# A change to a kernel

A Trainium2 kernel in raw Bass. Each change is traced through the code before it is run; then its result is given, and at the end why.

## The inputs

From the reference program:

~~~python
kernel_name = 'mk_seq_preln_d1_jaxref_r8_078685'
_drawn_inputs = setup_inputs
def setup_inputs(seed: int=0):
    np.random.seed(seed)
    _w = jnp.asarray
    def _L0_attn_setup():
        import jax, jax.numpy as jnp
        import numpy as np
        E = 128
        H = 16
        D = E // H
        WIN = 32
        STRIDE = 128
        G = 1
        B = 2
        L = 4097
        key = jax.random.key(seed)
        ks = jax.random.split(key, 9)
        s = 0.02
        return {'hidden_states': jax.random.normal(ks[0], (B, L, E), jnp.float32), 'Wq': jax.random.normal(ks[1], (E, E), jnp.float32) * s, 'bq': jnp.zeros((E,), jnp.float32), 'Wk': jax.random.normal(ks[2], (E, E), jnp.float32) * s, 'bk': jnp.zeros((E,), jnp.float32), 'Wv': jax.random.normal(ks[3], (E, E), jnp.float32) * s, 'bv': jnp.zeros((E,), jnp.float32), 'Wo': jax.random.normal(ks[4], (E, E), jnp.float32) * s, 'bo': jnp.zeros((E,), jnp.float32)}
    _L0_attn_in = _L0_attn_setup()
    def _L0_ffn_setup():
        import jax, jax.numpy as jnp
        import numpy as np
        NUM_EXPERTS = 8
        TOP_K = 2
        key = jax.random.key(seed)
        ks = jax.random.split(key, 5)
        B, L, E, H, N = (2, 256, 128, 256, NUM_EXPERTS)
        return {'x': jax.random.normal(ks[0], (B, L, E), dtype=jnp.float32), 'gate_kernel': jax.random.normal(ks[1], (E, N), dtype=jnp.float32) / np.sqrt(E), 'w0_kernel': jax.random.normal(ks[2], (N, E, H), dtype=jnp.float32) / np.sqrt(E), 'w1_kernel': jax.random.normal(ks[3], (N, E, H), dtype=jnp.float32) / np.sqrt(E), 'wo_kernel': jax.random.normal(ks[4], (N, H, E), dtype=jnp.float32) / np.sqrt(H)}
    _L0_ffn_in = _L0_ffn_setup()
    _d = {'L0_attn_hidden_states': _L0_attn_in['hidden_states'], 'L0_attn_Wq': _L0_attn_in['Wq'], 'L0_attn_bq': _L0_attn_in['bq'], 'L0_attn_Wk': _L0_attn_in['Wk'], 'L0_attn_bk': _L0_attn_in['bk'], 'L0_attn_Wv': _L0_attn_in['Wv'], 'L0_attn_bv': _L0_attn_in['bv'], 'L0_attn_Wo': _L0_attn_in['Wo'], 'L0_attn_bo': _L0_attn_in['bo'], 'L0_ffn_gate_kernel': _L0_ffn_in['gate_kernel'], 'L0_ffn_w0_kernel': _L0_ffn_in['w0_kernel'], 'L0_ffn_w1_kernel': _L0_ffn_in['w1_kernel'], 'L0_ffn_wo_kernel': _L0_ffn_in['wo_kernel']}
    _x0 = _d['L0_attn_hidden_states']
    _d['L0_attn_hidden_states'] = jax.random.normal(jax.random.fold_in(jax.random.key(seed), 1), (32, 256, 128), dtype=_x0.dtype)
    del _x0
    return _d
def setup_inputs(seed=0):
    import zlib
    import numpy as np
    out = dict(_drawn_inputs(seed))
    spreads = {'L0_attn_bq': (0.0, 0.8),
     'L0_attn_bk': (0.0, 0.8),
     'L0_attn_bv': (0.0, 0.317),
     'L0_attn_bo': (0.0, 0.1)}
    factors = {'L0_attn_Wq': 8.0, 'L0_attn_Wk': 8.0, 'L0_attn_Wv': 3.586}
    for name, (base, spread) in spreads.items():
        noise = np.random.default_rng([zlib.crc32(name.encode()), seed]).standard_normal(out[name].shape)
        drawn = base * np.exp(spread * noise) if base else spread * noise
        out[name] = jnp.asarray(drawn.astype(out[name].dtype))
    for name, factor in factors.items():
        out[name] = (out[name] * factor).astype(out[name].dtype)
    return out
~~~

## The kernel

This version passes the check below. Parts that the changes do not touch are left out, as marked.

~~~python
import concourse.bass as bass
from concourse import mybir
from contextlib import ExitStack
def preln_attention_moe_kernel(
    nc: bass.Bass,
    x: bass.AP,
    wq: bass.AP,
    bq: bass.AP,
    wk: bass.AP,
    bk: bass.AP,
    wv: bass.AP,
    bv: bass.AP,
# ... lines 13 to 19 left out
):
# ... lines 21 to 28 left out
    NSEQ, SEQ, E = x.shape
    NE, _, H = w0.shape
    HEADS, D, WIN = 16, 8, 32
    SCALE = float(D) ** -0.5
    EPS = 1e-5
    P = 128
    NB = 4
    TOK = NB * P
    NTOK = NSEQ * SEQ
    NT = NTOK // TOK
    NC = NTOK // P
# ... lines 40 to 47 left out
    WH, NO, XN, WL, TO, X1 = 0, 1, 2, 2 + E, 3 + E, 4 + E
    ROW = X1 + E
    NK = 2 * NE
# ... lines 51 to 53 left out
    NROWS = (DUMMY + 1) * P
    MAXB = (NTOK + (NE - 1) * (P - 1)) // P
    POS = 96
# ... lines 57 to 59 left out
    IN_RANGE = "the table is worked out on the chip from counts of rows; its entries are block starts and expert numbers"
# ... lines 61 to 64 left out
    BATCHES = [(2 * i, 2 * i + 1) for i in range(NT // 2 - 1)] + [(NT - 2,), (NT - 1,)]
    MAXC = 2 * NB
    EARLY = 4
    LOW_EARLY, LOW_MIXED, LOW_FULL, LOW_LAST, HIGH_EARLY, HIGH_FULL, HIGH_LAST = range(7)
    NUPD = 7
    EARLY_TILES = BATCHES[EARLY][-1] + 1
    SURE, SURE_MIXED, SURE_FULL = sure(EARLY_TILES, False), sure(EARLY_TILES, True), sure(NT, False)
    EARLY_END = (EARLY_TILES * TOK + NE * (P - 1)) // P
# ... lines 73 to 77 left out
    rows = [nc.dram_tensor(n, (NROWS, ROW), fp32).ap() for n in ("low_rows", "high_rows")]
    ctx = ExitStack()
    with ctx:
# ... lines 81 to 84 left out
        def sem(name):
            return ctx.enter_context(nc.semaphore(name))
# ... lines 87 to 90 left out
        half_power = sb("half_power", [P, NB])
        ones_row = sb("ones_row", [1, P])
        ones_b, before_b = sb("ones_b", [P, P], bf16), sb("before_b", [P, P], bf16)
        before = sb("before", [NE, NE])
        count_i, count_f = sb("count_i", [P, POS], i32), sb("count_f", [P, POS])
        part_i, part_f = sb("part_i", [P, 1], i32), sb("part_f", [P, 1])
        Wq, Wk, Wv, Wo, WkT = (sb(n, [P, E]) for n in ("Wq", "Wk", "Wv", "Wo", "WkT"))
        Bq, Bk, Bv = (sb(n, [P, 1]) for n in ("Bq", "Bk", "Bv"))
        bias_rows = sb("bias_rows", [2, E])
        bias_left, bias_parts = sb("bias_left", [2, E]), sb("bias_parts", [2, 3, E], bf16)
        bias3, in_window = sb("bias3", [3, 2, E], bf16), sb("in_window", [3, 2, P], bf16)
# ... lines 102 to 105 left out
        W2 = sb("W2", [P, NE, HC, E])
        XP = sb("XP", [P, NC, ROW])
        stats1, stats2 = sb("stats1", [P, NB, 6]), sb("stats2", [P, NB, 6])
        mv1, mv2 = sb("mv1", [P, NB, 2]), sb("mv2", [P, NB, 2])
        var1, var2 = sb("var1", [P, NB]), sb("var2", [P, NB])
        rstd1, rstd2 = sb("rstd1", [P, NB]), sb("rstd2", [P, NB])
        minus_mean, shift1 = sb("minus_mean", [P, NB]), sb("shift1", [P, NB])
        xn1 = sb("xn1", [P, 3, NB, E])
# ... lines 114 to 117 left out
        Wv_heads = sb("Wv_heads", [P, 4, E])
        v_heads = sb("v_heads", [P, 2, NB, HG, VC])
        ctx_rec, ctx_rows = sb("ctx_rec", [P, HG, 4]), sb("ctx_rows", [P, E])
# ... lines 121 to 134 left out
        onehot = sb("onehot", [P, MAXC, NK], bf16)
        picked, place = sb("picked", [P, MAXC, 2, NE]), sb("place", [P, MAXC, 2])
        first_place = sb("first_place", [P, 2, NE])
        base = sb("base", [P, 2, NE])
        dst = sb("dst", [P, NC], u32)
        pad_rows = sb("pad_rows", [P, ROW])
        exp_col = sb("exp_col", [P, 16])
        vals, one_zero = sb("vals", [NE, 2]), sb("one_zero", [NE, 2])
        ones_e = sb("ones_e", [NE, NE])
        add_of, times_of = sb("add_of", [P, 1]), sb("times_of", [P, 1])
        Z = sb("Z", [NE, 3, POS])
        pad_at = sb("pad_at", [NE, 2], i32)
        table_f = sb("table_f", [2, 2, POS])
        blocks = sb("blocks", [2, NUPD, POS], i32)
        xg = sb("xg", [P, RING, ROW])
        x_hi, x_lo = sb("x_hi", [P, NUP, P], fp32r), sb("x_lo", [P, NUP, P], fp32r)
        sil, hid = sb("sil", [P, NUP, H]), sb("hid", [P, NUP, H])
# ... lines 152 to 157 stand in the diff
            return F[:, 2 if b < APART else (2, 6)[b % 2]]
        def xt_bank(b):
            return F[:, 3 if b < APART else (3, 7)[b % 2]]
        x_in = [sem(f"x_in{t}") for t in range(NT)]
        small_in, moe_in = sem("small_in"), sem("moe_in")
        pool_consts, ident_ready, masks_ready, dve_consts = (
            sem(n) for n in ("pool_consts", "ident_ready", "masks_ready", "dve_consts"))
        wkT_done, wkT_ready, bias_done, bias_ready, parts_ready, bias_in = (
            sem(n) for n in ("wkT_done", "wkT_ready", "bias_done", "bias_ready", "parts_ready", "bias_in"))
        w_hi_ready, w_lo_ready = sem("w_hi_ready"), sem("w_lo_ready")
        v_consts, wv_ready = sem("v_consts"), sem("wv_ready")
        (stats1_ready, scale1_ready, xn1_ready, T1_done, xT_ready, QK_done, q_first_ready, qk_ready,
         V_done, v_heads_ready, q_glob_ready, U_done, U_ready) = (
            sem(n) for n in ("stats1_ready", "scale1_ready", "xn1_ready", "T1_done", "xT_ready", "QK_done",
                             "q_first_ready", "qk_ready", "V_done", "v_heads_ready", "q_glob_ready", "U_done", "U_ready"))
        (S_done, G_done, ws_ready, gshift_ready, wp_ready, pg_ready, wpT_ready, diag_ready, PGT_done, pgT_ready,
         CT_done, rows_ready, TR_done, C_ready, mix_done, gmix_ready, Z_done, zctx_ready, O_done, x1_ready) = (
# ... lines 175 to 182 stand in the diff
        dummy_in, pad_ready, pads_in = sem("dummy_in"), sem("pad_ready"), [sem("pads_in0"), sem("pads_in1")]
        cnt_done, n_ready, cum_done, Z_ready, table_done, table_ready = (
            sem(n) for n in ("cnt_done", "n_ready", "cum_done", "Z_ready", "table_done", "table_ready"))
        xg_in = [sem(f"xg_in{q}") for q in range(RING)]
        stored = [sem(f"stored{q}") for q in range(RING)]
        XT_done, x_hi_ready, x_lo_ready, UP_done, sil_ready, hid_ready, HT_done, hT_ready, Y_done, y_ready = (
            sem(n) for n in ("XT_done", "x_hi_ready", "x_lo_ready", "UP_done", "sil_ready", "hid_ready", "HT_done",
                             "hT_ready", "Y_done", "y_ready"))
        def need(eng, s, n):
            if n > 0:
                eng.wait_ge(s, n)
        def has(t):
            return 0 <= t < NT
        def tile_rows(t, c, n):
            return XP[:, t * NB:(t + 1) * NB, c:c + n]
        def batch_ending(t):
            for m, tiles in enumerate(BATCHES):
                if tiles[-1] == t:
                    return m
            return None
        def batch_with(t):
            return next(m for m, tiles in enumerate(BATCHES) if t in tiles)
        def chunks_of(m):
            return BATCHES[m][0] * NB, len(BATCHES[m]) * NB
        def block_of(b):
            return b // MAXB, b % MAXB
        def update_of(b):
# ... lines 210 to 212 left out
            return LOW_EARLY if i < SURE else LOW_MIXED if i < SURE_MIXED else LOW_FULL if i < SURE_FULL else LOW_LAST
# ... lines 214 to 218 left out
        LB = len(BATCHES) - 1
# ... lines 220 to 222 left out
        def _(sp):
            def load_x(t):
                sp.dma_start(tile_rows(t, X1, E), x_v[t]).then_inc(x_in[t], 16)
            at = {}
            def load_block(b):
# ... lines 228 to 230 left out
                if b == 0 or update_of(b - 1) != u:
                    sp.wait_ge(table_ready, u + 1)
                if b == 0:
                    sp.wait_ge(scattered[0], (BATCHES[EARLY][-1] + 1) * NB * 16)
                if b == SURE:
                    sp.wait_ge(scattered[1], (NT - BATCHES[EARLY][-1] - 1) * NB * 16)
# ... lines 237 to 244 left out
            def pad_class(r, e):
                if r == 0 and e == 0:
                    sp.wait_ge(pad_ready, 1)
                row = sp.value_load(pad_at[e:e + 1, r:r + 1], min_val=0, max_val=DUMMY * P)
                sp.dma_start(rows[r][bass.ds(row, P)], pad_rows[:]).then_inc(pads_in[r], 16)
            load_x(0)
            for to, src in ((Wq, wq), (Wk, wk), (Wv, wv), (Wo, wo), (G, gate)):
                sp.dma_start(to[:], src).then_inc(small_in, 16)
            for to, src in ((Bq, bq), (Bk, bk), (Bv, bv)):
                sp.dma_start(to[:], src.rearrange("(p o) -> p o", o=1)).then_inc(small_in, 16)
            sp.dma_start(bias_rows[1:2, :], bo.rearrange("(o e) -> o e", o=1)).then_inc(small_in, 16)
            for t in range(1, NT):
# ... lines 257 to 273 left out
                sp.wait_ge(stored[q], ((NBLK - 1 - q) // RING + 1) * 16)
        @block.gpsimd
        def _(pool):
            g = nc.gpsimd
            def scale1(t):
                pool.wait_ge(stats1_ready, t + 1)
                need(pool, xn1_ready, t)
# ... lines 281 to 290 stand in the diff
                g.tensor_tensor(q_glob[:], q_first[:].unsqueeze(2).broadcast_to([P, NS, GR]),
                                head_mask[:].unsqueeze(1).broadcast_to([P, NS, GR]), ALU.mult).then_inc(q_glob_ready, 1)
            def scatter(m, c):
                pool.wait_ge(dst_ready, m + 1)
                g.indirect_dma_start(rows[0], bass.IndirectOffsetOnAxis(ap=dst[:, c:c + 1], axis=0), XP[:, c], None,
                                     bounds_check=NROWS - 1, oob_is_err=False).then_inc(scattered[0 if m <= EARLY else 1], 16)
            def rest_weights(n):
                pool.wait_ge(w_hi_ready, n + 1)
                g.tensor_tensor(W01[:, n, 1], W_in[:, n], W01[:, n, 0], ALU.subtract).then_inc(w_lo_ready, 1)
            def store_block(b):
                q, (r, i) = b % RING, block_of(b)
                pool.wait_ge(y_ready, b + 1)
                to, col, src, last = (rows[1], TO, xg[:, q], NROWS - 1) if r == 0 else (out_rows, NO, xg[:, q, X1:ROW], NTOK - 1)
                g.indirect_dma_start(to, bass.IndirectOffsetOnAxis(ap=xg[:, q, col:col + 1].bitcast(u32), axis=0),
                                     src, None, bounds_check=last, oob_is_err=False).then_inc(stored[q], 16)
            def later_constants():
                g.memset(ones_row[:], 1.0)
# ... lines 308 to 310 left out
                g.memset(before[:], 1.0)
                g.memset(ones_e[:], 1.0)
                g.memset(one_zero[:, 0:1], 1.0)
                g.memset(one_zero[:, 1:2], 0.0)
                g.memset(C[:], 0.0)
                g.memset(in_window[:], 1.0)
                pool.drain()
                g.memset(in_window[:, :, QC:P], 0.0)
                g.memset(in_window[:, 1, 0:1], 0.0)
                g.affine_select(out=before_b[:], in_=before_b[:], compare_op=ALU.is_ge, fill=0.0, base=-1,
                                pattern=[[1, P]], channel_multiplier=-1)
                g.affine_select(out=before[:], in_=before[:], compare_op=ALU.is_ge, fill=0.0, base=-1,
                                pattern=[[1, NE]], channel_multiplier=-1)
                g.iota(count_i[:], pattern=[[1, POS]], base=0, channel_multiplier=0)
                g.iota(part_i[:], pattern=[[0, 1]], base=0, channel_multiplier=1)
                g.iota(XP[:].bitcast(i32)[:, :, NO], pattern=[[P, NC]], base=0, channel_multiplier=1)
                g.memset(pad_rows[:], 0.0)
                pool.drain()
                g.memset(pad_rows[:].bitcast(u32)[:, NO:NO + 1], NTOK)
                g.memset(pad_rows[:].bitcast(u32)[:, TO:TO + 1], NROWS).then_inc(pool_consts, 1)
            g.memset(half_power[:], -0.5)
# ... lines 332 to 335 left out
            pool.drain()
            g.affine_select(out=ident[:], in_=ident[:], compare_op=ALU.not_equal, fill=1.0, base=0,
                            pattern=[[-1, P]], channel_multiplier=1).then_inc(ident_ready, 1)
            g.affine_select(out=head_mask[:], in_=head_mask[:], compare_op=ALU.is_ge, fill=0.0, base=0,
                            pattern=[[-D, GR]], channel_multiplier=1)
            g.affine_select(out=head_rows[:], in_=head_rows[:], compare_op=ALU.is_ge, fill=0.0, base=0,
                            pattern=[[-GR, 4], [0, D]], channel_multiplier=1)
            g.affine_select(out=group_rows[:], in_=group_rows[:], compare_op=ALU.is_ge, fill=0.0, base=0,
                            pattern=[[-4 * D, HG]], channel_multiplier=1)
            pool.drain()
            g.affine_select(out=head_mask[:], in_=head_mask[:], compare_op=ALU.is_ge, fill=0.0, base=D - 1,
                            pattern=[[D, GR]], channel_multiplier=-1)
            g.affine_select(out=head_rows[:], in_=head_rows[:], compare_op=ALU.is_ge, fill=0.0, base=GR - 1,
                            pattern=[[GR, 4], [0, D]], channel_multiplier=-1)
            g.affine_select(out=group_rows[:], in_=group_rows[:], compare_op=ALU.is_ge, fill=0.0, base=4 * D - 1,
                            pattern=[[4 * D, HG]], channel_multiplier=-1)
            pool.drain()
# ... lines 353 to 356 left out
            g.tensor_tensor(in_group[:], head_mask[:, 0:4], head_mask[:, 4:8], ALU.add)
            pool.drain()
            g.tensor_tensor(in_group[:], in_group[:], head_mask[:, 8:12], ALU.add)
            pool.drain()
            g.tensor_tensor(in_group[:], in_group[:], head_mask[:, 12:16], ALU.add)
            scale1(0)
            pool.drain()
            pool.wait_ge(small_in, 9 * 16)
            g.tensor_tensor(bq_group[:], in_group[:], Bq[:].broadcast_to([P, 4]), ALU.mult)
            g.tensor_tensor(bk_group[:], group_rows[:], Bk[:].broadcast_to([P, HG]), ALU.mult).then_inc(masks_ready, 1)
# ... lines 367 to 370 left out
            for s in range(NT + 1):
                if has(s - 1):
                    spread_q_first(s - 1)
                if has(s) and s > 1:
                    scale1(s)
                if s == 2:
                    later_constants()
# ... lines 378 to 387 stand in the diff
                if b < 4 * NB:
                    c = NC - 4 * NB + b
                    scatter(batch_with(c // NB), c)
        @block.scalar
        def _(act):
            s_ = nc.scalar
            def normalise1(t):
                act.wait_ge(scale1_ready, t + 1)
                need(act, mix_done, t - 2)
                for j in range(NB):
                    last = s_.activation(xn1[:, t % 3, j], XP[:, t * NB + j, X1:X1 + E], ACT.Identity,
# ... lines 399 to 458 left out
            def keep_x2T(t):
                act.wait_ge(T2_done, t + 1)
                need(act, LG_done, t)
                s_.activation(x2T[:], F[:, 6], ACT.Identity).then_inc(x2T_ready, 1)
# ... lines 463 to 466 left out
            def keep_base(m):
                act.wait_ge(dst_ready, m + 1)
                n = chunks_of(m)[1]
                s_.activation(base[:], F[:, 7, n * NK:(n + 1) * NK].rearrange("p (r e) -> p r e", e=NE), ACT.Identity).then_inc(base_ready, 1)
# ... lines 471 to 486 left out
            for s in range(NT + 1):
                if has(s - 2):
                    keep_mix(s - 2)
                if has(s - 1):
                    keep_U(s - 1)
                if has(s):
                    normalise1(s)
                if has(s - 2):
                    keep_context(s - 2)
                if has(s - 1):
                    exp_windows(s - 1)
                    exp_global(s - 1)
                if has(s):
                    keep_xT(s)
                if s == 0:
                    act.wait_ge(wkT_done, 1)
                    s_.activation(WkT[:], F[:, 5, 0:P], ACT.Identity).then_inc(wkT_ready, 1)
# ... lines 504 to 516 stand in the diff
                if has(s):
                    keep_q_first(s)
                if has(s - 1):
                    keep_pgT(s - 1)
                if has(s):
                    keep_v(s)
                if 6 <= s < 6 + NE:
                    split_weights(s - 6)
            keep_mix(NT - 1)
            keep_context(NT - 1)
            keep_x2T(NT - 2)
            for b in range(-2, NBLK + 2):
                if b == -1:
                    tanh(LB - 2)
                if b == 3:
                    keep_base(LB - 2)
                    tanh(LB - 1)
                if b == 6:
                    keep_base(LB - 1)
                    keep_x2T(NT - 1)
                if b == 9:
                    tanh(LB)
                if b == 12:
                    keep_base(LB)
# ... lines 541 to 547 left out
        def _(dve):
            v = nc.vector
            def spread(t, stats):
                for j in range(NB):
                    v.bn_stats(stats[:, j], XP[:, t * NB + j, X1:X1 + E])
# ... lines 553 to 555 left out
            def leave1(t):
                need(dve, scale1_ready, t)
                v.tensor_scalar(var1[:], mv1[:, :, 1], EPS, None, ALU.add)
                v.tensor_scalar(minus_mean[:], mv1[:, :, 0], -1.0, None, ALU.mult).then_inc(stats1_ready, 1)
            def statistics1(t):
                dve.wait_ge(x_in[t], 16)
                spread(t, stats1)
                dve.drain()
                gather(stats1, mv1)
                dve.drain()
                leave1(t)
            def statistics2(t):
                u = t + AHEAD1
                if has(u):
                    dve.wait_ge(x_in[u], 16)
                    spread(u, stats1)
# ... lines 572 to 591 stand in the diff
                sc = F[:, 2].rearrange("p (b k) -> p b k", k=WIN)
                v.tensor_reduce(wmax[:], sc, AX.X, ALU.max)
                dve.drain()
                v.tensor_tensor(ws[:].rearrange("p (b k) -> p b k", k=WIN), sc,
                                wmax[:].unsqueeze(2).broadcast_to([P, HG * NB, WIN]), ALU.subtract).then_inc(ws_ready, 1)
            def global_scores(t):
                dve.wait_ge(G_done, t + 1)
# ... lines 599 to 601 left out
                dve.drain()
                v.tensor_tensor(gtop[:], gmax[:], bias, ALU.add)
                dve.drain()
                v.tensor_scalar(gshift[:], gtop[:], bias, -SCALE, ALU.subtract, ALU.mult).then_inc(gshift_ready, 1)
# ... lines 606 to 609 left out
            def turn_global_probs(t):
# ... lines 611 to 613 left out
                dve.drain()
                n = NS * GR
                v.tensor_scalar(grec_diag[:], ident[0:n, 0:n], grec[:, 0:1], None, ALU.mult).then_inc(diag_ready, 1)
            def window_context(t):
# ... lines 618 to 621 left out
                dve.drain()
                v.tensor_tensor(ctx_rows[:].rearrange("p (c g d) -> p c g d", c=HG, d=D),
                                ctx_v[:, :, 0:4 * D].rearrange("p c (g d) -> p c g d", d=D),
                                ctx_rec[:].unsqueeze(3).broadcast_to([P, HG, 4, D]), ALU.mult).then_inc(rows_ready, 1)
            def global_context(t):
# ... lines 627 to 629 left out
                v.tensor_tensor(zmask[:], F[:, 5, n:2 * n].rearrange("p (s h) -> p s h", s=NS),
                                head_mask[:].unsqueeze(1).broadcast_to([P, NS, GR]), ALU.mult)
                dve.drain()
                v.tensor_reduce(C[:, 0:NB:2, 0], zmask[:], AX.X, ALU.add).then_inc(zctx_ready, 1)
            def add_attention(t):
                dve.wait_ge(O_done, t + 1)
                dve.wait_ge(xn1_ready, t + 1)
                v.tensor_tensor(tile_rows(t, X1, E), tile_rows(t, X1, E),
                                F[:, 5].rearrange("p (j e) -> p j e", e=E), ALU.add).then_inc(x1_ready, 1)
            def top_two(t, c):
                dve.wait_ge(LG_done, t + 1)
                for j in range(NB):
                    v.max(top[:, c + j], F[:, 6, j * NE:(j + 1) * NE])
                dve.drain()
                for j in range(NB):
                    last = v.max_index(top_no[:, c + j], top[:, c + j], F[:, 6, j * NE:(j + 1) * NE])
                last.then_inc(top_ready, 1)
            def classes(m):
                n = chunks_of(m)[1]
                need(dve, rank_done, m)
                dve.drain()
                v.tensor_copy(top_nof[:, 0:n], top_no[:, 0:n, 0:2])
                v.tensor_tensor(gap[:, 0:n], top[:, 0:n, 0], top[:, 0:n, 1], ALU.subtract)
                dve.drain()
# ... lines 654 to 657 left out
                dve.drain()
                v.scalar_tensor_tensor(signed_gap[:, 0:n], turned[:, 0:n], -0.5, gap[:, 0:n], ALU.add, ALU.mult).then_inc(sgap_ready, 1)
# ... lines 660 to 663 left out
            def places(m):
                c0, n = chunks_of(m)
                dve.wait_ge(tanh_ready, m + 1)
                v.tensor_scalar(XP[:, c0:c0 + n, WL], tanh_gap[:, 0:n], 0.5, 0.5, ALU.mult, ALU.add)
                v.tensor_scalar(XP[:, c0:c0 + n, WH], tanh_gap[:, 0:n], -0.5, 0.5, ALU.mult, ALU.add)
                dve.wait_ge(rank_done, m + 1)
                v.tensor_tensor(picked[:, 0:n].rearrange("p j r e -> p j (r e)"),
                                F[:, 7, 0:n * NK].rearrange("p (j c) -> p j c", c=NK), onehot[:, 0:n], ALU.mult)
                dve.drain()
                v.tensor_reduce(place[:, 0:n], picked[:, 0:n], AX.X, ALU.add)
                dve.drain()
                v.tensor_copy(dst[:, c0:c0 + n], place[:, 0:n, 0])
                v.tensor_copy(XP[:].bitcast(u32)[:, c0:c0 + n, TO], place[:, 0:n, 1]).then_inc(dst_ready, 1)
            (c_first, c_a, c_b, c_full, c_cum, c_n, c_end, c_early0, c_early1, c_gold0, c_gold1, c_all0, c_all1) = (
                exp_col[0:NE, i:i + 1] for i in range(13))
            def numbers():
                v.tensor_copy(count_f[:], count_i[:])
                v.tensor_copy(part_f[:], part_i[:])
                v.memset(exp_col[:], 0.0)
                dve.drain()
                v.tensor_scalar(first_place[:, 0], count_f[:, 0:NE], float(CROWS), None, ALU.mult)
                v.tensor_scalar(first_place[:, 1], count_f[:, 0:NE], float(CROWS), None, ALU.mult)
                v.tensor_scalar(c_first, part_f[0:NE], float(BPC), None, ALU.mult)
                v.tensor_copy(vals[:, 1:2], part_f[0:NE])
                v.tensor_scalar(add_of[:], part_f[:], -float(DUMMY), float(DUMMY), ALU.mult, ALU.add)
                v.tensor_scalar(times_of[:], part_f[:], -float(P - 1), float(P), ALU.mult, ALU.add).then_inc(dve_consts, 1)
            def role_of(u):
                return 0 if u <= LOW_LAST else 1
# ... lines 692 to 700 stand in the diff
                rows_of = {LOW_EARLY: c_early0, LOW_MIXED: c_early0, HIGH_EARLY: c_early1}.get(u, (c_all0, c_all1)[role_of(u)])
                if u in (LOW_MIXED, LOW_LAST, HIGH_LAST):
                    v.scalar_tensor_tensor(c_a, gold, -float(P), rows_of, ALU.mult, ALU.add)
                    dve.drain()
                    v.tensor_scalar(c_n, c_a, 0.0, None, ALU.is_gt).then_inc(n_ready, 1)
                    return
                v.tensor_scalar(c_a, rows_of, 1.0 / P, -(P - 1) / (2.0 * P), ALU.mult, ALU.add)
                dve.drain()
                v.tensor_scalar(c_b, c_a, ROUND, None, ALU.add)
                dve.drain()
                v.scalar_tensor_tensor(c_full, c_b, -ROUND, gold, ALU.add, ALU.max)
                dve.drain()
                v.tensor_tensor(c_n, c_full, gold, ALU.subtract).then_inc(n_ready, 1)
# ... lines 714 to 720 stand in the diff
                v.tensor_scalar(Z[:, 0], count_f[0:NE, :], c_cum, None, ALU.is_ge)
                v.tensor_scalar(vals[:, 0:1], c_a, c_cum, -float(DUMMY), ALU.subtract, ALU.add)
                dve.drain()
                v.scalar_tensor_tensor(Z[:, 1], count_f[0:NE, :], c_end, Z[:, 0], ALU.is_lt, ALU.mult)
                v.tensor_tensor(gold, gold, c_n, ALU.add)
                dve.drain()
                v.tensor_tensor(Z[:, 2], Z[:, 1], count_f[0:NE, :], ALU.mult).then_inc(Z_ready, 1)
            def write_table(u):
# ... lines 729 to 737 stand in the diff
                dve.wait_ge(bias_ready, 1)
                dve.wait_ge(small_in, 9 * 16)
                v.tensor_copy(bias_parts[:, 0], bias_rows[:])
                dve.drain()
                v.tensor_tensor(bias_left[:], bias_rows[:], bias_parts[:, 0], ALU.subtract)
                dve.drain()
                v.tensor_copy(bias_parts[:, 1], bias_left[:])
                dve.drain()
                v.tensor_tensor(bias_left[:], bias_left[:], bias_parts[:, 1], ALU.subtract)
                dve.drain()
                v.tensor_copy(bias_parts[:, 2], bias_left[:]).then_inc(parts_ready, 1)
            def product(b):
                dve.wait_ge(sil_ready, b + 1)
                need(dve, HT_done, b - NUP + 1)
                v.tensor_tensor(hid[:, b % NUP], sil[:, b % NUP], up_bank(b)[:, H:2 * H], ALU.mult).then_inc(hid_ready, 1)
            def rest_x(b):
                dve.wait_ge(x_hi_ready, b + 1)
                v.tensor_tensor(x_lo[:, b % NUP], xt_bank(b)[:, 0:P], x_hi[:, b % NUP], ALU.subtract).then_inc(x_lo_ready, 1)
            def keep_y(b):
# ... lines 757 to 760 left out
                v.scalar_tensor_tensor(xg[:, q, X1:ROW], Y[:, 0:E], xg[:, q, col:col + 1], xg[:, q, X1:ROW],
                                       ALU.mult, ALU.add).then_inc(y_ready, 1)
# ... lines 763 to 765 left out
                if t == 0:
                    dve.wait_ge(small_in, 9 * 16)
                    for i in range(4):
                        last = v.tensor_copy(Wv_heads[:, i].rearrange("p (c g d) -> p c g d", c=HG, d=D)[:, :, i],
                                             Wv[:].rearrange("p (c g d) -> p c g d", c=HG, d=D)[:, :, i])
                    last.then_inc(wv_ready, 1)
            split_bias()
# ... lines 773 to 782 stand in the diff
                    global_context(s - 2)
                if has(s - 1):
                    global_scores(s - 1)
                m = batch_ending(s - 4)
                if m is not None:
                    classes(m)
                if has(s - 1):
                    turn_window_probs(s - 1)
                    turn_global_probs(s - 1)
# ... lines 792 to 799 stand in the diff
                    places(m)
                if has(s - 3):
# ... lines 802 to 811 stand in the diff
                if b == 0:
                    add_attention(NT - 1)
                    statistics2(NT - 1)
                if b == 1:
                    top_two(NT - 2, 0)
# ... lines 817 to 824 stand in the diff
                    top_two(NT - 1, 0)
                    classes(LB)
                if b == 11:
                    places(LB)
                if b == TABLE + 5:
                    keep_counts(1)
                    count_blocks(LOW_MIXED)
                for u in range(1, NUPD):
                    if b == TABLE + 4 * u + 2:
                        place_blocks(u)
                    if b == TABLE + 4 * u + 4:
                        write_table(u)
# ... lines 837 to 845 left out
        def _(pe):
            mm = nc.tensor.matmul
            def keep_busy(bank, n):
                for i in range(n):
                    mm(F[:, bank], ones_b[:], filler[:], start=True, stop=True)
# ... lines 851 to 856 left out
            def project_qk(t):
# ... lines 858 to 860 left out
                mm(F[:, 0, 0:nq], Wq[:], xw[:, :, 0:QC], start=True, stop=True)
                mm(F[:, 0, nq:nq + NB * WIN], Wk[:], xw[:, :, 1:QC], start=True, stop=True).then_inc(QK_done, 1)
            def project_v(t):
# ... lines 864 to 866 left out
                for w in range(NB):
                    keys = xT[:, t % 2, w * P + 1:w * P + QC]
                    for i in range(4):
                        last = mm(F[WIN * i:WIN * (i + 1), 1, w * E:(w + 1) * E], keys, Wv_heads[:, i], start=True, stop=True)
                last.then_inc(V_done, 1)
            def fold_keys(t):
# ... lines 873 to 876 left out
                mm(F[:, 1, 0:NS * GR], WkT[:], q_glob[:].rearrange("p s h -> p (s h)"), start=True, stop=True).then_inc(U_done, 1)
            def score_windows(t):
                pe.wait_ge(qk_ready, t + 1)
                need(pe, ws_ready, t)
                for w in range(NB):
                    last = mm(F[:, 2, w * P:(w + 1) * P], q_heads[:, w].rearrange("p g q -> p (g q)"),
                              k_groups[:, w].rearrange("p c k -> p (c k)"), start=True, stop=True)
                last.then_inc(S_done, 1)
            def score_global(t):
                pe.wait_ge(U_ready, t + 1)
                need(pe, pgT_ready, t)
                mm(F[0:NS * GR, 3, SEQ:SEQ + 1], q_glob[:].rearrange("p s h -> p (s h)"), Bk[:], start=True, stop=True)
                for b in range(NS):
                    last = mm(F[b * GR:(b + 1) * GR, 3, 0:SEQ], U[:, b * GR:(b + 1) * GR],
                              xT[:, t % 2, b * SEQ:(b + 1) * SEQ], start=True, stop=True)
                last.then_inc(G_done, 1)
            def turn_global_probs(t):
# ... lines 894 to 896 left out
                for c in range(SEQ // P):
                    last = mm(F[:, 3, SEQ + c * n:SEQ + (c + 1) * n], pg[:, c * P:(c + 1) * P], grec_diag[:], start=True, stop=True)
                last.then_inc(PGT_done, 1)
            def window_context(t):
# ... lines 901 to 903 left out
                for w in range(NB):
                    for c in range(HG):
                        last = mm(F[WIN * w:WIN * (w + 1), 4, c * VC:(c + 1) * VC], wt[:, w, c], v_heads[:, t % 2, w, c],
                                  start=True, stop=True)
                last.then_inc(CT_done, 1)
            def turn_context(t):
                pe.wait_ge(rows_ready, t + 1)
                nc.tensor.transpose(F[:, 4, CT:CT + E], ctx_rows[:], ident[:]).then_inc(TR_done, 1)
            def mix_global(t):
                pe.wait_ge(pgT_ready, t + 1)
                need(pe, x1_ready, t)
                for b in range(NS):
                    for c in range(SEQ // P):
                        last = mm(F[:, 5, b * GR:(b + 1) * GR], xn1[:, t % 3, b * 2 + c], pgT[:, c, b * GR:(b + 1) * GR],
                                  start=(c == 0), stop=(c == SEQ // P - 1))
                last.then_inc(mix_done, 1)
            def project_mix(t):
                pe.wait_ge(gmix_ready, t + 1)
                n = NS * GR
                mm(F[:, 5, n:2 * n], Wv[:], gmix[:], start=True, stop=True).then_inc(Z_done, 1)
            def project_out(t):
# ... lines 925 to 929 left out
                attn = F[:, 5].rearrange("p (j e) -> p j e", e=E)
                mm(attn, ones_b[0:3, :], bias3[:, 1].unsqueeze(1).broadcast_to([3, NB, E]), start=True, stop=False)
                for j in range(NB):
                    mm(F[0:QC, 5, j * E:(j + 1) * E], C[:, j], Wo[:], start=False, stop=False)
                for r in range(2):
                    last = mm(attn[:, r:NB:2], in_window[:, r], bias3[:, 0].unsqueeze(1).broadcast_to([3, 2, E]),
                              start=False, stop=(r == 1))
# ... lines 937 to 942 stand in the diff
                for j in range(NB):
                    last = nc.tensor.transpose(F[:, 6, j * P:(j + 1) * P], XP[:, t * NB + j, XN:XN + E], ident[:])
                last.then_inc(T2_done, 1)
# ... lines 946 to 951 stand in the diff
            def rank_tokens(m):
# ... lines 953 to 960 stand in the diff
                R = F[:, 7, 0:(n + 1) * NK].rearrange("p (j c) -> p j c", c=NK)
                so_far = first_place[0:1] if m == 0 else base[0:1]
                mm(R.rearrange("p j (r e) -> p j r e", e=NE), ones_row[:],
                   so_far.unsqueeze(1).broadcast_to([1, n + 1, 2, NE]), start=True, stop=False)
                mm(R[:, 0:n], before_b[:], onehot[:, 0:n], start=False, stop=False)
                for d in range(1, n + 1):
                    last = mm(R[:, d:n + 1], ones_b[:], onehot[:, 0:n + 1 - d], start=False, stop=(d == n))
                last.then_inc(rank_done, 1)
            def count_rows(k):
# ... lines 970 to 986 stand in the diff
                if b == 0:
                    pe.wait_ge(pgT_ready, NT)
                if b <= APART:
                    need(pe, x_lo_ready, b)
                if b == APART + 1:
                    pe.wait_ge(table_ready, NUPD)
                nc.tensor.transpose(xt_bank(b)[:, 0:P], xg[:, q, XN:XN + E], ident[:]).then_inc(XT_done, 1)
            expert = {}
            def load_experts(b):
                r, i = block_of(b)
                if group_at(b):
                    u = update_of(b)
                    if b == 0 or update_of(b - 1) != u:
                        pe.wait_ge(table_ready, u + 1)
# ... lines 1001 to 1004 left out
            def up(b, expert):
                pe.wait_ge(x_lo_ready, b + 1)
                if b == 0:
                    pe.wait_ge(q_first_ready, NT)
                if b == 1:
                    pe.wait_ge(U_ready, NT)
                if b <= APART + 1:
                    need(pe, hid_ready, b - 1)
                if b == APART + 2:
                    pe.wait_ge(x1_ready, NT)
# ... lines 1015 to 1017 left out
                mm(up_bank(b), x_hi[:, b % NUP], hi, start=True, stop=False)
                mm(up_bank(b), x_hi[:, b % NUP], lo, start=False, stop=False)
                mm(up_bank(b), x_lo[:, b % NUP], hi, start=False, stop=True).then_inc(UP_done, 1)
            def turn_h(b):
                pe.wait_ge(hid_ready, b + 1)
                if b == 0:
                    pe.wait_ge(ws_ready, NT)
                if b <= APART:
                    need(pe, hT_ready, b)
                if b == APART + 1:
                    pe.wait_ge(top_ready, NT)
# ... lines 1029 to 1031 left out
            def down(b, expert):
                pe.wait_ge(hT_ready, b + 1)
                need(pe, y_ready, b)
                if b == 0:
                    pe.wait_ge(C_ready, NT)
                w2_ = W2[:].rearrange("p n c e -> p (n c e)")
                for c in range(HC):
                    last = mm(Y[:, 0:E], hT[:, b % 2, c * P:(c + 1) * P], w2_[:, bass.ds(expert * (HC * E) + c * E, E)],
# ... lines 1040 to 1044 left out
            mm(F[0:1, 6, 0:E], Bv[:], Wo[:], start=True, stop=True).then_inc(bias_done, 1)
            for s in range(NT + 1):
                if has(s):
                    turn_x1(s)
                if has(s - 2):
                    project_out(s - 2)
                if has(s):
# ... lines 1052 to 1059 stand in the diff
                if has(s - 3):
                    score_experts(s - 3, 4 if m is not None else 2)
                if has(s):
                    project_v(s)
                if has(s - 1):
                    turn_global_probs(s - 1)
                if has(s):
                    score_windows(s)
                if has(s - 1):
                    mix_global(s - 1)
                if has(s):
                    fold_keys(s)
                if has(s - 1):
                    turn_context(s - 1)
# ... lines 1074 to 1085 stand in the diff
                    score_experts(NT - 2)
                if b == 1:
                    rank_tokens(LB - 2)
                if b == 5:
                    rank_tokens(LB - 1)
                    turn_x2(NT - 1)
                if b == 7:
                    score_experts(NT - 1)
                if b == 10:
                    rank_tokens(LB)
                if b == TABLE + 4:
                    count_rows(1)
                for u in range(1, NUPD):
                    if b == TABLE + 4 * u + 2:
                        first_numbers(u)
                    if b == TABLE + 4 * u + 4:
                        tabulate(u)
# ... lines 1103 to 1131 left out
~~~

## The check

Each version is built for the chip and then run in the instruction-level simulator with its race detector on. The run must end, and the outputs must be finite and agree with the reference within bounds. A version can fail by a data race, a semaphore race, a deadlock, NaN or inf, wrong values, a read of memory that it has not written, or a refusal by the build. The simulator fills memory that was never written with NaN and refuses most reads of bytes that still belong to an earlier tile. The race detector takes semaphore waits and drains, with what follows from them, as order. Queue order serves between TensorE's matmuls and transposes, except in the row-tile case below; on another engine it does not order a compute instruction's write after an earlier compute instruction's read, whatever the distance. It also counts as data races, when nothing orders them, two engines on one PSUM bank and 32-partition quadrant, reads included; two matmuls from different row tiles of one tiling mode into one bank and quadrant; and two Pool instructions in which different Q7 cores both read or both write the same 16 partitions, the cores being counted from each operand's start partition. A wait on an engine's compute instruction covers its earlier compute instructions. Most reads of SBUF or PSUM bytes last written under another tensor's name are refused, padding included.

## Change 1, to the kernel above

~~~diff
--- before.py
+++ after.py
@@ -152,6 +152,8 @@
         hT = sb("hT", [P, 2, H])
         F = pb("F", [P, 8, TOK])
         Y = F[:, 4]
+        def table_bank(u):
+            return F[:, 6, NB * NK:NB * NK + 16 + POS] if u == LOW_EARLY else F[:, 7, 0:16 + POS]
         def up_bank(b):
             return F[:, b % 2 if b < APART else (0, 1, 5)[(b - APART) % 3]]
         def ht_bank(b):
@@ -175,8 +177,8 @@
             sem(n) for n in ("S_done", "G_done", "ws_ready", "gshift_ready", "wp_ready", "pg_ready", "wpT_ready",
                              "diag_ready", "PGT_done", "pgT_ready", "CT_done", "rows_ready", "TR_done", "C_ready", "mix_done", "gmix_ready",
                              "Z_done", "zctx_ready", "O_done", "x1_ready"))
-        stats2_ready, scale2_ready, xn2_ready, T2_done, x2T_ready, LG_done, top_ready = (
-            sem(n) for n in ("stats2_ready", "scale2_ready", "xn2_ready", "T2_done", "x2T_ready", "LG_done", "top_ready"))
+        stats2_ready, xn2_ready, T2_done, x2T_ready, LG_done, top_ready = (
+            sem(n) for n in ("stats2_ready", "xn2_ready", "T2_done", "x2T_ready", "LG_done", "top_ready"))
         onehot_ready, sgap_ready, tanh_ready, rank_done, dst_ready, base_ready = (
             sem(n) for n in ("onehot_ready", "sgap_ready", "tanh_ready", "rank_done", "dst_ready", "base_ready"))
         scattered = [sem("scattered_early"), sem("scattered_late")]
@@ -281,10 +283,14 @@
                 g.tensor_tensor(rstd1[:], var1[:], half_power[:], ALU.pow)
                 pool.drain()
                 g.tensor_tensor(shift1[:], minus_mean[:], rstd1[:], ALU.mult).then_inc(scale1_ready, 1)
-            def scale2(t):
+            def normalise2(t):
                 pool.wait_ge(stats2_ready, t + 1)
-                need(pool, xn2_ready, t)
-                g.tensor_tensor(rstd2[:], var2[:], half_power[:], ALU.pow).then_inc(scale2_ready, 1)
+                g.tensor_tensor(rstd2[:], var2[:], half_power[:], ALU.pow)
+                pool.drain()
+                for j in range(NB):
+                    last = g.tensor_scalar(XP[:, t * NB + j, XN:XN + E], XP[:, t * NB + j, X1:X1 + E],
+                                           mv2[:, j, 0:1], rstd2[:, j:j + 1], ALU.subtract, ALU.mult)
+                last.then_inc(xn2_ready, 1)
             def spread_q_first(t):
                 pool.wait_ge(q_first_ready, t + 1)
                 need(pool, G_done, t)
@@ -378,10 +384,10 @@
                 if has(s - 6):
                     scatter_tile(s - 6)
                 if has(s - 2):
-                    scale2(s - 2)
+                    normalise2(s - 2)
                 if 7 <= s < 7 + NE:
                     rest_weights(s - 7)
-            scale2(NT - 1)
+            normalise2(NT - 1)
             scatter_tile(NT - 5)
             for b in range(NBLK):
                 store_block(b)
@@ -504,13 +510,13 @@
                     act.wait_ge(bias_done, 1)
                     s_.activation(bias_rows[0:1, :], F[0:1, 6, 0:E], ACT.Identity).then_inc(bias_ready, 1)
                     act.wait_ge(masks_ready, 1)
+                m = batch_ending(s - 5)
+                if m is not None:
+                    keep_base(m)
                 if has(s - 3):
                     keep_x2T(s - 3)
                 if has(s):
                     keep_qk(s)
-                m = batch_ending(s - 5)
-                if m is not None:
-                    keep_base(m)
                 m = batch_ending(s - 4)
                 if m is not None:
                     tanh(m)
@@ -572,20 +578,14 @@
                 dve.drain()
                 spread(t, stats2)
                 dve.drain()
+                need(dve, xn2_ready, t)
                 gather(stats2, mv2)
                 if has(u):
                     gather(stats1, mv1)
-                need(dve, scale2_ready, t)
                 dve.drain()
                 v.tensor_scalar(var2[:], mv2[:, :, 1], EPS, None, ALU.add).then_inc(stats2_ready, 1)
                 if has(u):
                     leave1(u)
-            def normalise2(t):
-                dve.wait_ge(scale2_ready, t + 1)
-                for j in range(NB):
-                    last = v.tensor_scalar(XP[:, t * NB + j, XN:XN + E], XP[:, t * NB + j, X1:X1 + E],
-                                           mv2[:, j, 0:1], rstd2[:, j:j + 1], ALU.subtract, ALU.mult)
-                last.then_inc(xn2_ready, 1)
             def window_scores(t):
                 dve.wait_ge(S_done, t + 1)
                 need(dve, wp_ready, t)
@@ -692,9 +692,9 @@
             def keep_counts(k):
                 dve.wait_ge(cnt_done, k + 1)
                 for r, to in enumerate((c_all0, c_all1) if k else (c_early0, c_early1)):
-                    v.scalar_tensor_tensor(to, c_first, -float(P), F[0:NE, 7, 2 * r:2 * r + 1], ALU.mult, ALU.add)
+                    v.scalar_tensor_tensor(to, c_first, -float(P), table_bank(LOW_FULL if k else LOW_EARLY)[0:NE, 2 * r:2 * r + 1], ALU.mult, ALU.add)
                 if k == 1:
-                    v.tensor_copy(pad_at[:], F[0:NE, 7, 0:4:2]).then_inc(pad_ready, 1)
+                    v.tensor_copy(pad_at[:], table_bank(LOW_FULL)[0:NE, 0:4:2]).then_inc(pad_ready, 1)
                 dve.drain()
             def count_blocks(u):
                 gold = (c_gold0, c_gold1)[role_of(u)]
@@ -714,7 +714,7 @@
             def place_blocks(u):
                 gold = (c_gold0, c_gold1)[role_of(u)]
                 dve.wait_ge(cum_done, u + 1)
-                v.tensor_copy(c_cum, F[0:NE, 7, 1:2])
+                v.tensor_copy(c_cum, table_bank(u)[0:NE, 1:2])
                 v.tensor_tensor(c_a, gold, c_first, ALU.add)
                 dve.drain()
                 v.tensor_tensor(c_end, c_cum, c_n, ALU.add)
@@ -729,9 +729,9 @@
                 r = role_of(u)
                 dve.wait_ge(table_done, u + 1)
                 if u in (LOW_EARLY, HIGH_EARLY):
-                    v.tensor_copy(table_f[:, r], F[0:2, 7, 16:16 + POS])
+                    v.tensor_copy(table_f[:, r], table_bank(u)[0:2, 16:16 + POS])
                 else:
-                    v.tensor_tensor(table_f[:, r], table_f[:, r], F[0:2, 7, 16:16 + POS], ALU.add)
+                    v.tensor_tensor(table_f[:, r], table_f[:, r], table_bank(u)[0:2, 16:16 + POS], ALU.add)
                 dve.drain()
                 v.tensor_scalar(blocks[:, u], table_f[:, r], add_of[0:2], times_of[0:2], ALU.add, ALU.mult).then_inc(table_ready, 1)
             def split_bias():
@@ -773,10 +773,6 @@
             for s in range(NT + 1):
                 if has(s - 1):
                     window_scores(s - 1)
-                if has(s - 3):
-                    normalise2(s - 3)
-                if s == BATCHES[EARLY][-1] + 6:
-                    place_blocks(0)
                 if s == 2:
                     dve.wait_ge(pool_consts, 1)
                 if has(s - 2):
@@ -792,8 +788,6 @@
                 if has(s - 2):
                     add_attention(s - 2)
                     statistics2(s - 2)
-                if s == BATCHES[EARLY][-1] + 6:
-                    write_table(0)
                 if has(s - 1):
                     window_context(s - 1)
                 if m is not None:
@@ -802,10 +796,13 @@
                     top_two(s - 3, (s - 3) % 2 * NB)
                 if s == 3:
                     numbers()
-                if s == BATCHES[EARLY][-1] + 5:
+                if s == EARLY_TILES + 4:
                     keep_counts(0)
                     count_blocks(LOW_EARLY)
-            normalise2(NT - 2)
+                if s == EARLY_TILES + 5:
+                    place_blocks(LOW_EARLY)
+                if s == EARLY_TILES + 6:
+                    write_table(LOW_EARLY)
             global_context(NT - 1)
             classes(LB - 2)
             for b in range(-2, NBLK + 3):
@@ -817,8 +814,6 @@
                 if b == 2:
                     places(LB - 2)
                     classes(LB - 1)
-                if b == 3:
-                    normalise2(NT - 1)
                 if b == 5:
                     places(LB - 1)
                 if b == 8:
@@ -937,6 +932,12 @@
                 last.then_inc(O_done, 1)
             def turn_x2(t):
                 need(pe, top_ready, t)
+                if t == EARLY_TILES + 2:
+                    pe.wait_ge(n_ready, 1)
+                if t == EARLY_TILES + 3:
+                    pe.wait_ge(Z_ready, 1)
+                if t == EARLY_TILES + 4:
+                    pe.wait_ge(table_ready, 1)
                 pe.wait_ge(xn2_ready, t + 1)
                 if t == 0:
                     pe.wait_ge(bias_ready, 1)
@@ -946,6 +947,12 @@
             def score_experts(t, fill=0):
                 pe.wait_ge(x2T_ready, t + 1)
                 keep_busy(6, fill)
+                if t == EARLY_TILES + 1:
+                    count_rows(0)
+                if t == EARLY_TILES + 2:
+                    first_numbers(LOW_EARLY)
+                if t == EARLY_TILES + 3:
+                    tabulate(LOW_EARLY)
                 for j in range(NB):
                     last = mm(F[:, 6, j * NE:(j + 1) * NE], x2T[:, j * P:(j + 1) * P], G[:], start=True, stop=True)
                 last.then_inc(LG_done, 1)
@@ -953,8 +960,6 @@
                 n = chunks_of(m)[1]
                 if m == 0:
                     pe.wait_ge(dve_consts, 1)
-                if m > EARLY:
-                    pe.wait_ge(table_ready, 1)
                 pe.wait_ge(onehot_ready, m + 1)
                 need(pe, dst_ready, m)
                 need(pe, base_ready, m)
@@ -970,17 +975,17 @@
                 pe.wait_ge(base_ready, len(BATCHES) if k else EARLY + 1)
                 need(pe, table_ready, k)
                 for r in range(2):
-                    last = mm(F[0:NE, 7, 2 * r:2 * r + 1], base[0:1, r], ones_row[:, 0:1], start=True, stop=True)
+                    last = mm(table_bank(LOW_FULL if k else LOW_EARLY)[0:NE, 2 * r:2 * r + 1], base[0:1, r], ones_row[:, 0:1], start=True, stop=True)
                 last.then_inc(cnt_done, 1)
             def first_numbers(u):
                 gold = exp_col[0:NE, 9:10] if u <= LOW_LAST else exp_col[0:NE, 10:11]
                 pe.wait_ge(n_ready, u + 1)
-                mm(F[0:NE, 7, 1:2], before[:], exp_col[0:NE, 5:6], start=True, stop=False)
-                mm(F[0:NE, 7, 1:2], ones_e[:], gold, start=False, stop=True).then_inc(cum_done, 1)
+                mm(table_bank(u)[0:NE, 1:2], before[:], exp_col[0:NE, 5:6], start=True, stop=False)
+                mm(table_bank(u)[0:NE, 1:2], ones_e[:], gold, start=False, stop=True).then_inc(cum_done, 1)
             def tabulate(u):
                 pe.wait_ge(Z_ready, u + 1)
-                mm(F[0:2, 7, 16:16 + POS], vals[:], Z[:, 1], start=True, stop=False)
-                mm(F[0:2, 7, 16:16 + POS], one_zero[:], Z[:, 2], start=False, stop=True).then_inc(table_done, 1)
+                mm(table_bank(u)[0:2, 16:16 + POS], vals[:], Z[:, 1], start=True, stop=False)
+                mm(table_bank(u)[0:2, 16:16 + POS], one_zero[:], Z[:, 2], start=False, stop=True).then_inc(table_done, 1)
             def turn_x(b):
                 q = b % RING
                 pe.wait_ge(xg_in[q], b // RING * 16 + 16)
@@ -1052,8 +1057,6 @@
                     project_qk(s)
                 if has(s - 1):
                     window_context(s - 1)
-                if s == BATCHES[EARLY][-1] + 6:
-                    tabulate(0)
                 m = batch_ending(s - 4)
                 if m is not None:
                     rank_tokens(m)
@@ -1074,12 +1077,8 @@
                     project_mix(s - 1)
                 if has(s):
                     score_global(s)
-                if s == BATCHES[EARLY][-1] + 5:
-                    count_rows(0)
                 if has(s - 2):
                     turn_x2(s - 2)
-                if s == BATCHES[EARLY][-1] + 5:
-                    first_numbers(LOW_EARLY)
             for b in range(-2, NBLK + 3):
                 if b == 0:
                     project_out(NT - 1)
~~~

### Trace

1. The hunks in order.
 - `table_bank(u)`: bank 6 columns 64:176 for LOW_EARLY, bank 7 columns 0:112 otherwise.
 - The semaphore `scale2_ready` goes.
 - Pool: `scale2` becomes `normalise2`, writing `rstd2` and XN of `XP`, and incrementing `xn2_ready`.
 - ACT: `keep_base` moves ahead of `keep_x2T`.
 - DVE: `statistics2` waits on `xn2_ready` before `gather(stats2, mv2)`, and the DVE `normalise2` and its calls go.
 - `keep_counts`, `place_blocks` and `write_table` read `table_bank`. The early table's three DVE steps run at the ends of s = EARLY_TILES+4, +5 and +6.
 - PE: `turn_x2` gains three waits, and `score_experts` gains the three early-table steps.
 - `rank_tokens` loses its `table_ready` wait, the table matmuls use `table_bank`, and the old call sites go.

2. Constants. NTOK is 32·256 = 8192, so NT = 16. BATCHES are seven pairs (0,1) to (12,13), then (14,) and (15,). EARLY = 4 gives (8,9), so EARLY_TILES = 10. The loops run s = 0..16, so the DVE steps fall at s = 14, 15 and 16, all inside the loop. On PE, `score_experts(s - 3)` gives t = 11, 12, 13 at the same s. `turn_x2(s - 2)` gives 12, 13, 14, matching its added tests.

3. Does Pool overwrite `rstd2` while its previous `tensor_scalar` reads it? The wait on `xn2_ready` has gone from Pool, and queue order there would not serve. `pool.wait_ge(stats2_ready, t + 1)` depends on DVE, which passed `need(dve, xn2_ready, t)` first. For t = 1, DVE waits for xn2_ready 1, the increment of normalise2(0)'s last instruction, before raising stats2_ready to 2. For t = 15 it waits for 15. The chain closes it. For t = 0 there is no earlier reader.

4. `mv2` now has a Pool reader, as `var2` already had. DVE rewrites both after that same wait, which covers `pow` and all four `tensor_scalar`s. `pool.drain()` separates `pow` from the reads of `rstd2`. X1 is written by `add_attention`, earlier on DVE than the increment of stats2_ready, with drains between. The operands are fp32 SBUF tensors with [P,1] scalars of one dtype. No PSUM is touched, so the Trainium skill's PSUM page, by which GpSimd cannot access PSUM, is respected. Every operand starts at partition 0, so the Q7 cores keep their own partitions.

5. Who reads XN? `turn_x2` waits for `xn2_ready` t+1. The scatter DMA waits for dst_ready, which follows ranks, the top two, logits and that transpose. Both follow Pool's write through semaphores.

6. Does Pool's heavier loop deadlock? At s it runs `scatter_tile(s - 6)` and then `normalise2(s - 2)`. Tile 10 at s = 16 needs batch 5's places, done by DVE at s = 15. DVE's statistics2(14) at s = 16 needs xn2_ready 14, from Pool's normalise2(13) at s = 15. That needs stats2_ready 14, raised by DVE at s = 15. Each link points backwards. After the loop, `normalise2(NT - 1)` waits for statistics2(15) at b = 0, whose own wait is for xn2_ready 15. PE uses the result at b = 5.

7. Bank 6, counts, s = 14. PE's score_experts(11) waits for x2T, writes the whole bank with `keep_busy`, then runs `count_rows(0)` into columns 64:68, partitions 0:8, and then the logits into 0:32. Could DVE read the counts while PE writes logits in the same quadrant? `keep_counts(0)` stands after `top_two(11)`, which waits for LG_done 12, after the last logit. The next PE write to bank 6 is turn_x2(12), held by `n_ready` 1, raised after `keep_counts`. ACT's keep_x2T(12) follows that transpose. No overlap remains.

8. Are the inputs of `count_rows(0)` right? It waits for base_ready 5. ACT does `keep_base(4)` at s = 14, because batch 4 ends at tile 9 and 9+5 = 14, now before keep_x2T(11). Its dst_ready 5 comes from DVE at s = 13. With the old position PE would still have been fed, since count follows x2T, project_qk(14) and score_windows(13) either way. Can `keep_base(5)` replace `base` too early? It needs dst_ready 6, hence rank_done 6, from a PE instruction at s = 15 issued after the counts. The Trainium skill's TensorE page says MATMULs start and complete in program order, so the read is over.

9. s = 15. PE's score_experts(12) runs `keep_busy`, then first_numbers into column 65, two matmuls in a row (start then accumulate), then the logits. The later start clears written bits on a finished group; the PSUM page says only bits are cleared, not data, so column 65 stays. DVE reads it in `place_blocks` after top_two(12), hence after the logits. turn_x2(13) waits for Z_ready 1, which comes after that read.

10. s = 16. `tabulate` writes columns 80:176, partitions 0:2, inside score_experts(13). DVE's `write_table` reads after top_two(13), and turn_x2(14) waits for table_ready 1. Columns 64:176 stay inside the 512-column bank and clear of the logits. All the matmuls start at row 0, so there are no two row tiles of one mode.

11. Do the new PE waits form a cycle? turn_x2(12), (13) and (14) wait for the end of DVE's iteration s. DVE there needs CT_done, LG_done, O_done, rank_done and the new steps' cnt_done, cum_done or table_done, all issued earlier in PE's same iteration, and S_done, G_done, Z_done, PGT_done and TR_done from the iteration before. `places(5)` at s = 15 needs tanh, which on ACT follows keep_x2T(12) and keep_qk(15), fed by earlier PE work. No cycle.

12. What went with the removed lines? `rank_tokens`'s table_ready wait guarded bank 7 from the early table, which no longer lies there. Its waits on dst_ready and base_ready still guard bank 7's readers. `xn2_ready` used to imply DVE progress into iteration s+1; now it implies statistics2 only. The printed PE steps carry their own waits (`ws_ready`, `pgT_ready`, `x1_ready`, `top_ready`). The waits of `project_qk`, `project_v`, `fold_keys`, `turn_x1` and window_context are partly left out, so they cannot be tested here.

13. Later updates: u ≥ 1 still use bank 7 with the same columns, and `keep_counts(1)` uses LOW_FULL, also bank 7. `need(pe, table_ready, k)` is met. DVE's scratch columns are separated by drains of the intervening iterations. SP's table_ready 1 now comes at s = 16, merely later.

14. Forecast: the riskiest new access is DVE's read of table columns in bank 6 beside PE's logits and transposes. LG_done before it and the three `turn_x2` waits after it close it. The only residue is a left-out PE wait that leaned on the old DVE meaning of `xn2_ready`, which would be a data race. A pass is expected.

Verdict before the run: it passes the check (chance of passing: 81 in 100).

### Result

The version passed the check.

## Why change 1 passed

A near version failed with a data race:

~~~text
PsumBankConflict: PSUM bank conflict (core 0): DVE READ(F) and the earlier PE WRITE(F) both use PSUM bank 6, partitions 0-31, and nothing orders them: the earlier instruction is PE instruction #1029 and engine DVE is only synchronized with PE instructions through #1027.
Prior Instruction I-8584 :  PE Matmult out=[dt.float32@F_set+3138:[[4096, 8], [1, 1]]] in=[dt.float32@ones_row_set:[[128, 1], [1, 1]], dt.float32@base_set+8:[[16, 1], [1, 8]]] start_tensor_calc=True stop_tensor_calc=True tile_size=(32, 32) tile_position=(0, 0)  update:S[cnt_done]++1
[cut]
~~~

From that version to this one:

~~~diff
--- before.py
+++ after.py
@@ -948,4 +948,10 @@
                 pe.wait_ge(x2T_ready, t + 1)
                 keep_busy(6, fill)
+                if t == EARLY_TILES + 1:
+                    count_rows(0)
+                if t == EARLY_TILES + 2:
+                    first_numbers(LOW_EARLY)
+                if t == EARLY_TILES + 3:
+                    tabulate(LOW_EARLY)
                 for j in range(NB):
                     last = mm(F[:, 6, j * NE:(j + 1) * NE], x2T[:, j * P:(j + 1) * P], G[:], start=True, stop=True)
@@ -1057,10 +1063,4 @@
                 if has(s - 3):
                     score_experts(s - 3, 4 if m is not None else 2)
-                if s == EARLY_TILES + 4:
-                    count_rows(0)
-                if s == EARLY_TILES + 5:
-                    first_numbers(LOW_EARLY)
-                if s == EARLY_TILES + 6:
-                    tabulate(LOW_EARLY)
                 if has(s):
                     project_v(s)
~~~

The easiest place to break was `top_two`, where DVE reads the logits in bank 6 (`v.max`, `v.max_index`) while the early table is written into the same bank and quadrant. `score_experts` issues `count_rows(0)`, `first_numbers(LOW_EARLY)` and `tabulate(LOW_EARLY)` before the logits, and `last.then_inc(LG_done, 1)` sits on the last logit matmul. So `dve.wait_ge(LG_done, t + 1)` also covers the table matmuls. Afterwards `turn_x2` waits on `n_ready`, `Z_ready` and `table_ready` before PE writes bank 6 again.

The near version called the three steps after `score_experts`, behind the `LG_done` increment. Its message names the second count matmul: offset 3138 is 6·512 + 66, the input is `base_set+8`, and it updates `cnt_done`. That is PE #1029, while DVE was synchronized only through #1027, likely the logit matmul carrying `LG_done`. The DVE reader is not named. It is likely in `top_two`, since `keep_counts` waits on `cnt_done`, which covers #1029.

The deciding rule comes from the stated check and the message: two engines on one bank and quadrant need an order, reads included, and a wait on a compute instruction covers its engine's earlier compute instructions. The PSUM page of the Trainium skill names the same collision for the chip.

The trace in hindsight. The forecast was right. Step 7 decided it, with steps 9, 10 and 14: counts, sums and table precede the logits, and DVE reads after `LG_done`. Step 7 asked only about reading counts during logit writes; the near version's likely pair, logits read during count writes, was not asked, though the order it recorded closes that too.

One slip in step 7: "into columns 64:68". The slice `2 * r:2 * r + 1` for r = 0 and 1 writes columns 64 and 66 only; nothing rests on it.

Step 12 left PE waits in left-out lines untested, and step 6 used `scatter_tile`, whose body is not printed. The pass settles both doubts for the checker, not for the chip.

To carry over. When new matmuls are put into a PSUM bank that another engine already reads, check that they are issued before the matmul whose semaphore releases that reader, or else behind a wait for that reader, and that each write to the bank waits for the readers before it, the new ones included.
